# A change to a kernel

A Trainium2 kernel in raw Bass. Each change is traced through the code before it is run; then its result is given, and at the end why.

## The inputs

From the reference program:

~~~python
kernel_name = 'mk_macaron_d1_jaxref_r8_d0baf5'
~~~

The reference program's inputs, by name, type and shape:

~~~text
L0_attn_x: float32 [4, 1024, 128]
L0_attn_w_q12: float32 [128, 256]
L0_attn_w_k12: float32 [128, 256]
L0_attn_w_v: float32 [128, 128]
L0_attn_lambda_q1: float32 [128]
L0_attn_lambda_k1: float32 [128]
L0_attn_lambda_q2: float32 [128]
L0_attn_lambda_k2: float32 [128]
L0_ffn_Wr: float32 [8, 128]
L0_ffn_br: float32 [8]
L0_ffn_W1: float32 [8, 512, 128]
L0_ffn_b1: float32 [8, 512]
L0_ffn_W2: float32 [8, 128, 512]
L0_ffn_b2: float32 [8, 128]
L0_ffn_gamma: float32 [128]
L0_ffn_beta: float32 [128]
~~~

## The kernel

This version passes the check below. Parts that the changes do not touch are left out, as marked.

~~~python
import concourse.bass as bass
from concourse import mybir
from contextlib import ExitStack
F32 = mybir.dt.float32
F32R = mybir.dt.float32r
I32 = mybir.dt.int32
ALU = mybir.AluOpType
ACT = mybir.ActivationFunctionType
AX_X = mybir.AxisListType.X
PE, DVE = mybir.EngineType.PE, mybir.EngineType.DVE
P = 128
class Steps:
# ... lines 13 to 16 left out
    def then(self, ins):
        ins.then_inc(self.sem, 1)
        self.n += 1
        self.eng.wait_ge(self.sem, self.start + self.n)
def macaron_kernel(nc, x_in, w_q12, w_k12, w_v, lq1, lk1, lq2, lk2, Wr, br, W1, b1, W2, b2, gamma, beta, out):
    BATCHES, S, D = x_in.shape
    E, F, _ = W1.shape
    TB = S // P
    NT = BATCHES * TB
    N = BATCHES * S
    FC = F // P
    PAIRS = 2 * TB
# ... lines 29 to 34 left out
    SCALE = float(D) ** -0.25
# ... lines 36 to 43 left out
    with ctx:
        def sb(name, cols, dt=F32, parts=P):
            return ctx.enter_context(nc.sbuf_tensor(name, [parts, cols], dt))
# ... lines 47 to 52 left out
        tgt = sb("tgt", NT * D)
# ... lines 54 to 58 left out
        brb = sb("brb", E)
        brt = sb("brt", E * TB)
        wrT = sb("wrT", E)
        wr = tgt[0:E, 0:D]
        b1r = tgt[0:E * FC, 6 * D:7 * D]
        qkw, wv = sb("qkw", 4 * D), sb("wv", D)
        ident, ones, upper = sb("ident", P), sb("ones", P), sb("upper", P)
# ... lines 66 to 72 stand in the diff
        G = E * TB
        lg, eq, oh1, oh2, cnt, pos, run = (sb(n, G) for n in ("lg", "eq", "oh1", "oh2", "cnt", "pos", "run"))
        first, segm = sb("first", G), sb("segm", G)
        m1, m2, kk, ex, den = (sb(n, TB) for n in ("m1", "m2", "kk", "ex", "den"))
        wts = sb("wts", NT * 2)
        slotf, slot = sb("slotf", 2 * TB), sb("slot", 2 * 2 * TB, I32)
        carry, base = sb("carry", E), sb("base", E)
        carry_i = sb("carry_i", E, I32)
# ... lines 81 to 83 left out
        weights_at = sb("weights_at", SLOTS, I32, parts=1)
        biases_at = sb("biases_at", SLOTS, I32, parts=1)
        row_of = sb("row_of", SLOTS, I32, parts=1)
        padrows = sb("padrows", ROW)
        xh, xl = sb("xh", 2 * P, F32R), sb("xl", 2 * P, F32R)
        zb = sb("zb", PAIRS * D)
        xn = sb("xn", TB * D)
# ... lines 91 to 103 left out
        eidf, offf, roff = (lent(SLOTS)[0:1, :] for _ in range(3))
        raw1, raw2 = scratch[:, 0:E * F], scratch[:, E * F:2 * E * F]
        mx, nb = sb("mx", 2 * TB), sb("nb", 2 * TB)
        l1, l2 = sb("l1", TB), sb("l2", TB)
        r1, r2, cc = sb("r1", TB), sb("r2", TB), sb("cc", TB)
        oT = sb("oT", QG * P)
        sq = oT
        ss, so = sb("ss", TB), sb("so", TB)
        (w_loaded, small_loaded, masks_made, pool_step, dve_step, wT_ps, w_half, w1_sb, w2_sb, wr_ps,
         lam_in, lam_ps, lam_exp, ln_stats, ln_rstd, rows_ready, rows_copied, tgtT_ps, tgtT_sb, logits_ps, lg_read,
         gap_ready, gap_exp, cnt_ready, prefix_ps, slots_ready, table_ready, pads_sent,
         xT_ps, xh_ready, xl_ready, h_ps, h_sb, hT_ps, hT_sb, y_ps, y_sb,
         z_used, xn_ready, xnT_ps, xnT_sb, proj_ps, proj_act, proj_dve,
         v_ps, v_sb, s_ps, nb_ready, p_ready, diff_ready, dT_ps, dT_sb, oT_ps, oT_sb, o_ps, values_added, beta_added,
         ss_ready, so_ready, x_done, stored) = (sem(n) for n in (
            "w_loaded", "small_loaded", "masks_made", "pool_step", "dve_step", "wT_ps", "w_half",
            "w1_sb", "w2_sb", "wr_ps", "lam_in", "lam_ps", "lam_exp", "ln_stats", "ln_rstd", "rows_ready",
            "rows_copied", "tgtT_ps", "tgtT_sb", "logits_ps", "lg_read", "gap_ready", "gap_exp", "cnt_ready",
            "prefix_ps", "slots_ready", "table_ready", "pads_sent", "xT_ps", "xh_ready",
            "xl_ready", "h_ps", "h_sb", "hT_ps", "hT_sb", "y_ps", "y_sb", "z_used", "xn_ready",
            "xnT_ps", "xnT_sb", "proj_ps", "proj_act", "proj_dve", "v_ps", "v_sb",
            "s_ps", "nb_ready", "p_ready", "diff_ready", "dT_ps", "dT_sb", "oT_ps", "oT_sb", "o_ps",
            "values_added", "beta_added", "ss_ready", "so_ready", "x_done", "stored"))
        x_loaded = [sem(f"x_loaded{b}") for b in range(BATCHES)]
        xt_loaded = [sem(f"xt_loaded{r}") for r in range(RING)]
        rows_sent = [sem(f"rows_sent{par}") for par in range(2)]
        went_by = sem("went_by")
        z_loaded = [sem(f"z_loaded{h}") for h in range(2)]
        y_sent = [sem(f"y_sent{r}") for r in range(RING)]
        def cols(t, i, n):
            return t[:, i * n:(i + 1) * n] if isinstance(i, int) else t[:, bass.ds(i * n, n)]
        x_v = x_in.rearrange("b (p j) d -> b p (j d)", p=P)
        out_v = out.rearrange("b (p j) d -> b p (j d)", p=P)
# ... lines 137 to 143 stand in the diff
        xt_v = xt.rearrange("p (r c) -> p r c", r=RING)
        def by_expert(t):
            return t[:, :].rearrange("p (e t) -> p e t", e=E)
        def by_tile(t):
            return t[:, :].rearrange("p (e t) -> p t e", e=E)
        def over_experts(t):
            return t[:, :].unsqueeze(2).broadcast_to([P, TB, E])
        def over_tiles(t):
            return t[:, :].unsqueeze(2).broadcast_to([P, E, TB])
        def expert_offsets(eng, table, step, at, s, n):
            _, values = nc.values_load_multi_w_load_instructions(
                table[0:1, s:s + n] if isinstance(s, int) else table[0:1, bass.ds(s, n)], engines=[eng], min_val=0, max_val=(E - 1) * step,
                skip_runtime_bounds_check_because="VectorE clamps the table to the last expert")
            return {at + i: value for i, value in enumerate(values)}
        N_SMALL = 13
        GROUPS = TB // QG
        def wait_apart(eng, *waits):
            for sem, v in waits:
                eng.wait_ge(sem, v)
            eng.sem_inc(went_by, 1)
        block = ctx.enter_context(nc.Block())
        @block.sync
        def _(sp):
            for b in range(BATCHES):
                sp.dma_start(x[:, b * TB * D:(b + 1) * TB * D], x_v[b]).then_inc(x_loaded[b], 16)
            sp.dma_start(raw2.rearrange("d (e f) -> d e f", e=E), W2.rearrange("e d f -> d e f")).then_inc(w_loaded, 16)
            def experts(p):
                if p == 0:
                    sp.wait_ge(masks_made, 1)
# ... lines 173 to 178 left out
                for par in range(2):
                    sp.wait_ge(rows_sent[par], 16 * PAIRS * BATCHES // 2 * (p + 1))
# ... lines 181 to 214 left out
        def _(pool):
            steps = Steps(pool, pool_step)
# ... lines 217 to 219 left out
            pool.memset(nhalf[:, :], -0.5)
# ... lines 221 to 223 left out
            pool.iota(dest[:, :], [[2 * S, BATCHES], [2, TB], [1, 2]], base=0, channel_multiplier=2 * TB)
            pool.iota(base[:, :], [[REGION, E]], base=0, channel_multiplier=0, allow_small_or_imprecise_dtypes=True)
            pool.iota(first[:, :], [[-1, E], [0, TB]], base=E, channel_multiplier=0, allow_small_or_imprecise_dtypes=True)
            pool.iota(tile128[:, :], [[P, NT]], base=0, channel_multiplier=0, allow_small_or_imprecise_dtypes=True)
            steps.then(pool.iota(sidx[:, :], [[1, SLOTS]], base=0, channel_multiplier=0, allow_small_or_imprecise_dtypes=True))
            pool.affine_select(out=ident[:, :], in_=ident[:, :], compare_op=ALU.not_equal, fill=1.0, base=0,
                               pattern=[[-1, P]], channel_multiplier=1)
            pool.affine_select(out=upper[:, :], in_=upper[:, :], compare_op=ALU.is_gt, fill=0.0, base=0,
                               pattern=[[1, P]], channel_multiplier=-1)
            pool.iota(padrows[:, D:ROW].bitcast(I32), [[0, 1]], base=2 * N, channel_multiplier=1)
            steps.then(pool.affine_select(out=by_expert(segm), in_=by_expert(segm), compare_op=ALU.not_equal, fill=0.0, base=0,
                                          pattern=[[0, E], [1, TB]], channel_multiplier=0))
            pool.nop().then_inc(masks_made, 1)
# ... lines 237 to 243 stand in the diff
                    xb = x[:, b * TB * D:(b + 1) * TB * D].rearrange("p (j d) -> p j d", j=TB)
                    pool.tensor_tensor(xb, xb, betab[:, :].unsqueeze(1).broadcast_to([P, TB, D]), ALU.add).then_inc(beta_added, 1)
            def scatter(p, b, par, tiles=range(TB)):
                if tiles[0] == 0:
                    wait_apart(pool, (slots_ready, BATCHES * p + b + 1), (rows_copied, BATCHES * p + b + 1))
                for j in tiles:
                    for k in range(2):
                        pool.indirect_dma_start(rows, bass.IndirectOffsetOnAxis(slot_v[:, par, j, k:k + 1], 0),
                                                rowbuf_v[:, par, j, k, :], None).then_inc(rows_sent[par], 16)
            def experts(p):
                def send(lap, r):
                    wait_apart(pool, (y_sb, SLOTS * p + lap * RING + r + 1))
                    pool.indirect_dma_start(results, bass.IndirectOffsetOnAxis(xt_v[:, r, D:ROW].bitcast(I32), 0),
# ... lines 257 to 261 left out
            def value_scale(b, g):
                pool.wait_ge(ss_ready, GROUPS * b + g + 1)
                part = slice(g * QG, (g + 1) * QG)
                steps.then(pool.tensor_scalar(so[:, part], ss[:, part], OUT_GAIN / D, OUT_GAIN * EPS, ALU.mult, ALU.add))
                steps.then(pool.tensor_tensor(so[:, part], so[:, part], nhalf[:, 0:QG], ALU.pow))
                pool.tensor_tensor(so[:, part], so[:, part], r1[:, part], ALU.mult).then_inc(so_ready, 1)
# ... lines 268 to 296 left out
            scatter(1, BATCHES - 2, 0, range(TB // 2, TB))
            scatter(1, BATCHES - 1, 1)
            add_beta(1)
            experts(1)
            for b in range(BATCHES):
                rstd(4 * BATCHES + b)
        @block.scalar
        def _(act):
            act.dma_start(wr[:, :], Wr).then_inc(small_loaded, 16)
            act.dma_start(brb[:, :], br.partition_broadcast(P)).then_inc(small_loaded, 16)
            act.dma_start(qkw[:, 0:2 * D], w_q12).then_inc(small_loaded, 16)
            act.dma_start(qkw[:, 2 * D:4 * D], w_k12).then_inc(small_loaded, 16)
            act.dma_start(wv[:, :], w_v).then_inc(small_loaded, 16)
            for i, l in enumerate((lq1, lk1, lq2, lk2)):
                act.dma_start(lamv[:, i:i + 1], l.rearrange("(d a) -> d a", a=1)).then_inc(small_loaded, 16)
            act.dma_start(gammab[:, :], gamma.partition_broadcast(P)).then_inc(small_loaded, 16)
            act.dma_start(betab[:, :], beta.partition_broadcast(P)).then_inc(small_loaded, 16)
            act.dma_start(bias_v[:, :, FC:BIAS], b2.partition_broadcast(P)).then_inc(small_loaded, 16)
            act.dma_start(b1r, b1.rearrange("e (c f) -> (e c) f", f=P)).then_inc(small_loaded, 16)
            act.dma_start(raw1.rearrange("f (g d) -> f g d", d=D), W1.rearrange("e (c f) d -> f (e c) d", f=P)).then_inc(w_loaded, 16)
            def weights(experts):
                for g in experts:
                    act.wait_ge(wT_ps, 2 * g + 1)
# ... lines 320 to 325 stand in the diff
                act.activation(rowbuf_v[:, par, :, 1, 0:D], rb, ACT.Copy)
                act.activation(cols(tgt, b, TB * D).rearrange("p (j d) -> p j d", j=TB), rb, ACT.Copy).then_inc(rows_copied, 1)
            def copy_tgtT(a, i):
                act.wait_ge(tgtT_ps, 2 * a + i + 1)
                act.activation(tgtT[:, i * 512:(i + 1) * 512], bank(7), ACT.Copy).then_inc(tgtT_sb, 1)
# ... lines 331 to 364 left out
            def copy_v(b, i):
                act.wait_ge(v_ps, 2 * b + i + 1)
                act.activation(v[:, i * 512:(i + 1) * 512], bank(7), ACT.Copy).then_inc(v_sb, 1)
# ... lines 368 to 376 left out
            def squares(b, g):
                act.wait_ge(o_ps, GROUPS * b + g + 1)
                for q in range(QG):
                    i = g * QG + q
# ... lines 381 to 387 stand in the diff
                        act.wait_ge(nb_ready, 2 * t + m + 1)
                        if m == 0 and t >= 3:
                            act.wait_ge(dT_ps, t - 2)
                        if m == 1 and t >= 2:
                            act.wait_ge(diff_ready, t - 1)
                        act.activation(pp, banks[:, 2 * m * 512:(2 * m + 2) * 512], ACT.Exp,
                                       bias=nb[:, 2 * i + m:2 * i + m + 1], scale=SCALE,
                                       accum_out=ll[:, i:i + 1]).then_inc(p_ready, 1)
                last, after = b > 0, b < BATCHES - 1
                a = BATCHES + b - 1
                for i in range(TB):
                    probabilities(i)
                    if last and i == 0:
                        dT_copy(b - 1, TB - 1)
                    if last and i == 2:
                        o_copy(b - 1, 1)
                    if last and i == 3:
                        squares(b - 1, 1)
                    if i >= 2:
# ... lines 407 to 419 stand in the diff
                    copy_proj(b + 1)
# ... lines 421 to 446 stand in the diff
            def three(o, ah, al, bh, bl):
                pe.matmul(o, ah, bh, start=True, stop=False)
                pe.matmul(o, ah, bl, start=False, stop=False)
                return pe.matmul(o, al, bh, start=False, stop=True)
            def small_weights():
                pe.wait_ge(masks_made, 1)
                pe.wait_ge(small_loaded, 16 * N_SMALL)
                pe.transpose(bank(4, 0, E), wr[:, :], ident[0:E, 0:E])
                pe.transpose(bank(4, E, E + E * FC), b1r, ident[0:E * FC, 0:E * FC]).then_inc(wr_ps, 1)
            def weights(experts):
                pe.wait_ge(w_loaded, 32)
                for g in experts:
                    if g >= 2:
                        pe.wait_ge(w1_sb, g - 1)
                        pe.wait_ge(w2_sb, g - 1)
# ... lines 462 to 464 left out
                    ins.then_inc(wT_ps, 1)
                    for c in range(FC):
                        k = g * FC + c
                        ins = pe.transpose(bank(2 + g % 2, c * P, (c + 1) * P), raw2[:, k * P:(k + 1) * P], ident[:, :])
                    ins.then_inc(wT_ps, 1)
            def turn_rows(a, par, i):
                pe.wait_ge(rows_ready, a + 1)
                if i:
                    pe.wait_ge(tgtT_sb, 2 * a + 1)
                for j in range(4):
                    ins = pe.transpose(bank(7, j * P, (j + 1) * P), rowbuf_v[:, par, 4 * i + j, 0, 0:D], ident[:, :])
                ins.then_inc(tgtT_ps, 1)
            def logits(a):
                pe.wait_ge(tgtT_sb, 2 * a + 2)
                lo = bank(7, 0, G).rearrange("p (e t) -> p e t", e=E)
                for j in range(TB):
                    ins = pe.matmul(lo[:, :, j], tgtT[:, j * P:(j + 1) * P], wrT[:, :], start=True, stop=True)
                ins.then_inc(logits_ps, 1)
# ... lines 483 to 486 left out
            def route(a, par):
                for i in range(2):
                    turn_rows(a, par, i)
                logits(a)
                prefix(a)
# ... lines 492 to 548 left out
            def turn_xn(b):
                pe.wait_ge(xn_ready, b + 1)
                if b:
                    pe.wait_ge(dT_sb, TB * b - 2)
                for t in range(TB):
                    ins = pe.transpose(bank(4 + t // 4, (t % 4) * P, (t % 4 + 1) * P), xn[:, t * D:(t + 1) * D], ident[:, :])
                ins.then_inc(xnT_ps, 1)
            def project(b):
                pe.wait_ge(xnT_sb, b + 1)
                for m in range(8):
# ... lines 559 to 561 left out
                    elif b:
                        pe.wait_ge(p_ready, 2 * TB * b - 1 + m // 2)
                    pe.matmul(bank(m % 4), qkw[:, (m // 2) * D:(m // 2 + 1) * D], xnT[:, h], start=True, stop=True).then_inc(proj_ps, 1)
            def project_v(b, i):
                if i:
                    pe.wait_ge(v_sb, 2 * b + 1)
# ... lines 568 to 587 left out
            def values(b, g, half):
                if half == 0:
                    pe.wait_ge(dT_sb, TB * b + (g + 1) * QG)
                    pe.wait_ge(v_sb, 2 * b + 2)
# ... lines 592 to 603 left out
            def attention(b):
                last, after = b > 0, b < BATCHES - 1
                a = BATCHES + b - 1
                pe.wait_ge(proj_act, 4 * b + 4)
                pe.wait_ge(proj_dve, 4 * b + 4)
                for i in range(TB):
                    scores(b, i)
                    if last and i == 0:
                        turn(b - 1, TB - 1)
                    if last and i in (1, 2):
                        values(b - 1, 1, i - 1)
                    if last and i == 3:
                        turn_back(b - 1, 1)
                        if b > 1:
                            pe.wait_ge(slots_ready, a)
                    if i >= 2:
                        turn(b, i - 2)
                    if i in (3, 4):
# ... lines 622 to 640 stand in the diff
                    pe.wait_ge(lg_read, a + 1)
                    prefix(a)
            small_weights()
            for b in range(BATCHES):
                route(b, b % 2)
                if 0 < b < 3:
                    weights(range((b - 1) * E // 2, b * E // 2))
            pe.wait_ge(lam_in, 1)
            pe.matmul(bank(5, 0, 2), ones[:, :], lamp[:, :], start=True, stop=True).then_inc(lam_ps, 1)
            pe.wait_ge(w1_sb, E)
            pe.wait_ge(w2_sb, E)
# ... lines 652 to 654 left out
            turn_xn(0)
            project(0)
            for b in range(BATCHES):
                attention(b)
            turn(BATCHES - 1, TB - 1)
            for half in range(2):
                values(BATCHES - 1, 1, half)
            turn_back(BATCHES - 1, 1)
            pe.wait_ge(slots_ready, 2 * BATCHES - 1)
            route(2 * BATCHES - 1, 1)
            pe.wait_ge(table_ready, 2)
            experts(1)
        @block.vector
        def _(dve):
            steps = Steps(dve, dve_step)
            def small_weights():
                dve.wait_ge(wr_ps, 1)
                dve.tensor_copy(wrT[:, :], bank(4, 0, E))
                dve.tensor_copy(bias_v[:, :, 0:FC], bank(4, E, E + E * FC).rearrange("p (e c) -> p e c", e=E))
                dve.tensor_copy(by_expert(brt), over_tiles(brb))
                dve.tensor_copy(carry[:, :], base[:, :])
                dve.tensor_scalar(gammab[:, :], gammab[:, :], 0.5, None, ALU.mult)
                dve.tensor_scalar(betab[:, :], betab[:, :], 0.5, None, ALU.mult)
                dve.tensor_tensor(lamp[:, 0:1], lamv[:, 0:1], lamv[:, 1:2], ALU.mult)
                dve.tensor_tensor(lamp[:, 1:2], lamv[:, 2:3], lamv[:, 3:4], ALU.mult).then_inc(lam_in, 1)
            def weights(experts):
                for g in experts:
                    dve.wait_ge(w_half, g + 1)
                    dve.tensor_tensor(w1l[:, g * F:(g + 1) * F], bank(g % 2), w1h[:, g * F:(g + 1) * F].bitcast(F32),
                                      ALU.subtract).then_inc(w1_sb, 1)
            def minus_lambda():
                dve.wait_ge(lam_exp, 1)
                steps.then(dve.tensor_tensor(nlam[:, :], lame[:, 1:2], lame[:, 0:1], ALU.subtract))
                steps.then(dve.tensor_scalar(nlam[:, :], nlam[:, :], -LAMBDA_INIT, None, ALU.add))
            def linked(ins):
                ins.then_inc(dve_step, 1)
                steps.n += 1
                wait_apart(dve, (dve_step, steps.start + steps.n))
            def tile_stats(st, src, tiles=range(TB)):
                for j in tiles:
                    ins = dve.bn_stats(st[:, j * 6:(j + 1) * 6], src(j))
                return ins
            def batch_stats(st, n):
# ... lines 698 to 708 stand in the diff
                return xn[:, j * D:(j + 1) * D]
            def x_stats(b, n):
                if n:
# ... lines 712 to 723 stand in the diff
            def choose(a):
                dve.wait_ge(lg_read, a + 1)
                for m, oh in ((m1, oh1), (m2, oh2)):
                    steps.then(dve.tensor_reduce(m[:, :], by_tile(lg), AX_X, ALU.max))
                    steps.then(dve.tensor_tensor(by_tile(eq), by_tile(lg), over_experts(m), ALU.is_equal))
                    steps.then(dve.tensor_tensor(eq[:, :], eq[:, :], first[:, :], ALU.mult))
                    steps.then(dve.tensor_reduce(kk[:, :], by_tile(eq), AX_X, ALU.max))
                    steps.then(dve.tensor_tensor(by_tile(oh), by_tile(eq), over_experts(kk), ALU.is_equal))
                    if oh is oh1:
                        steps.then(dve.scalar_tensor_tensor(lg[:, :], oh1[:, :], -3.0e38, lg[:, :], ALU.mult, ALU.add))
# ... lines 734 to 740 stand in the diff
                steps.then(dve.reciprocal(den[:, :], den[:, :]))
                dve.tensor_copy(w[:, :, 0], den[:, :])
                dve.tensor_tensor(w[:, :, 1], ex[:, :], den[:, :], ALU.mult)
                dve.wait_ge(prefix_ps, a + 1)
                steps.then(dve.tensor_tensor_scan(run[:, :], segm[:, :], bank(7, G, 2 * G), 0.0, ALU.mult, ALU.add))
                steps.then(dve.tensor_tensor(pos[:, :], run[:, :], bank(7, G, 2 * G), ALU.subtract))
                steps.then(dve.tensor_tensor(pos[:, :], pos[:, :], bank(7, 0, G), ALU.add))
                steps.then(dve.tensor_tensor(by_expert(pos), by_expert(pos), over_tiles(carry), ALU.add))
                steps.then(dve.tensor_tensor(carry[:, :], carry[:, :], by_expert(run)[:, :, TB - 1], ALU.add))
                sv = slotf[:, :].rearrange("p (t k) -> p t k", k=2)
                for k, oh in enumerate((oh1, oh2)):
# ... lines 752 to 759 stand in the diff
            def table():
                dve.tensor_copy(carry_i[:, :], carry[:, :])
                steps.then(dve.tensor_tensor(carry[:, :], carry[:, :], base[:, :], ALU.subtract))
                c1 = cmp1[:, :].rearrange("p (e t) -> p e t", e=E)
                steps.then(dve.tensor_tensor(c1, carry[0:1, :].unsqueeze(2).broadcast_to([1, E, NT]),
                                             tile128[:, :].unsqueeze(1).broadcast_to([1, E, NT]), ALU.is_gt))
                steps.then(dve.tensor_reduce(ntile[:, :], c1, AX_X, ALU.add))
                steps.then(dve.tensor_tensor_scan(tend[:, :], onesE[:, :], ntile[:, :], 0.0, ALU.mult, ALU.add))
# ... lines 768 to 770 left out
                steps.then(dve.tensor_reduce(eidf[:, :], c2, AX_X, ALU.add))
                steps.then(dve.tensor_tensor(c2, c2, ntile[:, :].unsqueeze(1).broadcast_to([1, SLOTS, E]), ALU.mult))
                steps.then(dve.tensor_reduce(offf[:, :], c2, AX_X, ALU.add))
                steps.then(dve.tensor_tensor(offf[:, :], sidx[:, :], offf[:, :], ALU.subtract))
                steps.then(dve.tensor_scalar(offf[:, :], offf[:, :], float(P), None, ALU.mult))
                steps.then(dve.scalar_tensor_tensor(roff[:, :], eidf[:, :], float(REGION), offf[:, :], ALU.mult, ALU.add))
                dve.tensor_scalar(row_of[:, :], roff[:, :], float(E * REGION), None, ALU.min)
                dve.tensor_scalar(weights_at[:, :], eidf[:, :], float(E - 1), float(F), ALU.min, ALU.mult)
                steps.then(dve.tensor_scalar(biases_at[:, :], eidf[:, :], float(E - 1), float(BIAS), ALU.min, ALU.mult))
                dve.tensor_copy(carry[:, :], base[:, :]).then_inc(table_ready, 1)
            def experts(p):
                def later(s, n):
                    return p > 0 or not isinstance(s, int) or s >= n
                def x_rest(s, u):
                    g, k = SLOTS * p + s, u % 2
                    dve.wait_ge(xh_ready, g + 1)
                    dve.tensor_tensor(xl[:, k * P:(k + 1) * P], bank(k, 0, P), xh[:, k * P:(k + 1) * P].bitcast(F32),
                                      ALU.subtract).then_inc(xl_ready, 1)
                def relu(s, u):
# ... lines 790 to 793 left out
                    for c in range(FC):
                        ins = dve.tensor_scalar(hT[:, k * F + c * P:k * F + (c + 1) * P], bank(4 + k, c * P, (c + 1) * P),
                                                biases[:, c:][:, bass.ds(b_at[u], 1)], 0.0, ALU.add, ALU.max)
                    ins.then_inc(hT_sb, 1)
                def add_b2(s, u):
# ... lines 799 to 803 left out
                    dve.tensor_tensor(ys[:, r * D:(r + 1) * D], bank(6 + k, 0, D), biases[:, FC:][:, bass.ds(b_at[u], D)], ALU.add).then_inc(y_sb, 1)
# ... lines 805 to 825 left out
            def merge_tiles(p, b, tiles):
                h = tiles[0] * 2 // TB
                dve.wait_ge(z_loaded[h], 16 * (BATCHES * p + b + 1))
                def w(j, k):
                    c = (b * TB + j) * 2 + k
                    return wts[:, c:c + 1]
                for j in tiles:
                    c = (b * TB + j) * D
                    ins = dve.scalar_tensor_tensor(xn_tile(j), zb[:, 2 * j * D:(2 * j + 1) * D], w(j, 0), tgt[:, c:c + D], ALU.mult, ALU.add)
                steps.then(ins)
                for j in tiles:
                    ins = dve.scalar_tensor_tensor(xn_tile(j), zb[:, (2 * j + 1) * D:(2 * j + 2) * D], w(j, 1), xn_tile(j), ALU.mult, ALU.add)
                if (tiles[-1] + 1) * 2 % TB == 0:
                    ins.then_inc(z_used, 1)
                    dve.wait_ge(z_used, 2 * (BATCHES * p + b) + h + 1)
                else:
                    steps.then(ins)
                return tile_stats(st_r, xn_tile, tiles)
            def merge_center(n):
                dve.wait_ge(ln_stats, n + 1)
                for j in range(TB):
                    ins = dve.scalar_tensor_tensor(xn_tile(j), xn_tile(j), mv[n % 2][:, j, 0:1], gammab[:, :], ALU.subtract, ALU.mult)
                steps.then(ins)
            def merge_add(p, b, n):
                dve.wait_ge(ln_rstd, n + 1)
                dve.wait_ge(beta_added, BATCHES * p + b + 1)
                for j in range(TB):
                    xj = x_tile(b)(j)
                    ins = dve.scalar_tensor_tensor(xj, xn_tile(j), rs[n % 2][:, j:j + 1], xj, ALU.mult, ALU.add)
                if p:
                    ins.then_inc(x_done, 1)
                    dve.wait_ge(x_done, b + 1)
                else:
                    steps.then(ins)
            def merge(p, b, n):
                for h in range(2):
                    ins = merge_tiles(p, b, range(h * TB // 2, (h + 1) * TB // 2))
                linked(ins)
# ... lines 864 to 871 stand in the diff
                    dve.tensor_copy(qk[:, m * 512:(m + 1) * 512], bank(m % 4)).then_inc(proj_dve, 1)
            def add_values(b, g):
                dve.wait_ge(so_ready, GROUPS * b + g + 1)
                for q in range(QG):
                    i = g * QG + q
                    xi = x_tile(b)(i)
                    ins = dve.scalar_tensor_tensor(xi, bank(6, q * P, (q + 1) * P), so[:, i:i + 1], xi, ALU.mult, ALU.add)
                ins.then_inc(values_added, 1)
                dve.wait_ge(values_added, GROUPS * b + g + 1)
            def attention(b, n):
                def maxima(i):
                    for m in range(2):
# ... lines 884 to 886 left out
                        dve.tensor_scalar(nb[:, c], mx[:, c], -SCALE, None, ALU.mult).then_inc(nb_ready, 1)
                def difference(i):
# ... lines 889 to 892 left out
                    steps.then(dve.tensor_scalar(cc[:, c], l1[:, c], r2[:, c], nlam[:, 0:1], ALU.mult, ALU.mult))
                    pp = p1[(TB * b + i) % 3]
                    dve.scalar_tensor_tensor(pp, p2[i % 2], cc[:, c], pp, ALU.mult, ALU.add).then_inc(diff_ready, 1)
                last, after = b > 0, b < BATCHES - 1
                a = BATCHES + b - 1
                for i in range(TB):
# ... lines 899 to 925 stand in the diff
                    choose(a)
                if after:
                    copy_proj(b + 1, (1, 3))
                difference(TB - 1)
                if after:
                    copy_proj(b + 1, (5, 7))
                add_values(b, 0)
                if last:
                    place(a, b - 1)
                return n
            for b in range(2):
                dve.wait_ge(x_loaded[b], 16)
# ... lines 938 to 944 stand in the diff
                if 0 < b < 3:
                    weights(range((b - 1) * E // 2, b * E // 2))
            minus_lambda()
            table()
            experts(0)
# ... lines 950 to 963 stand in the diff
                merge(1, b, n + 1 + b)
_INS = ['L0_attn_x', 'L0_attn_w_q12', 'L0_attn_w_k12', 'L0_attn_w_v', 'L0_attn_lambda_q1', 'L0_attn_lambda_k1',
        'L0_attn_lambda_q2', 'L0_attn_lambda_k2', 'L0_ffn_Wr', 'L0_ffn_br', 'L0_ffn_W1', 'L0_ffn_b1', 'L0_ffn_W2',
        'L0_ffn_b2', 'L0_ffn_gamma', 'L0_ffn_beta']
# ... lines 968 to 985 left out
~~~

## The check

Each version is built for the chip and then run in the instruction-level simulator with its race detector on. The run must end, and the outputs must be finite and agree with the reference within bounds. A version can fail by a data race, a semaphore race, a deadlock, NaN or inf, wrong values, a read of memory that it has not written, or a refusal by the build. The simulator fills memory that was never written with NaN and refuses most reads of bytes that still belong to an earlier tile. The race detector takes semaphore waits and drains, with what follows from them, as order. Queue order serves between TensorE's matmuls and transposes, except in the row-tile case below; on another engine it does not order a compute instruction's write after an earlier compute instruction's read, whatever the distance. It also counts as data races, when nothing orders them, two engines on one PSUM bank and 32-partition quadrant, reads included; two matmuls from different row tiles of one tiling mode into one bank and quadrant; and two Pool instructions in which different Q7 cores both read or both write the same 16 partitions, the cores being counted from each operand's start partition. A wait on an engine's compute instruction covers its earlier compute instructions. Most reads of SBUF or PSUM bytes last written under another tensor's name are refused, padding included.

## Change 1, to the kernel above

~~~diff
--- before.py
+++ after.py
@@ -66,7 +66,7 @@
         lamv, lamp, lame, nlam = sb("lamv", 4), sb("lamp", 2), sb("lame", 2), sb("nlam", 1)
         nhalf = sb("nhalf", TB)
         st_x, st_r = sb("st_x", TB * 6), sb("st_r", TB * 6)
-        mv2, rs2 = sb("mv", 2 * TB * 2), sb("rs", 2 * TB)
+        mv2, rs2, nm2 = sb("mv", 2 * TB * 2), sb("rs", 2 * TB), sb("nm", 2 * TB)
         rowbuf = sb("rowbuf", 2 * TB * 2 * ROW)
         dest = sb("dest", NT * 2, I32)
         tgtT = sb("tgtT", TB * P)
@@ -137,7 +137,7 @@
         results_v = results.rearrange("(b p j) d -> b p (j d)", p=P, b=BATCHES)
         rowbuf_v = rowbuf[:, :].rearrange("p (a j k r) -> p a j k r", a=2, j=TB, k=2)
         mv = [mv2[:, i * 2 * TB:(i + 1) * 2 * TB].rearrange("p (j c) -> p j c", c=2) for i in range(2)]
-        rs = [rs2[:, i * TB:(i + 1) * TB] for i in range(2)]
+        rs, nm = ([t[:, i * TB:(i + 1) * TB] for i in range(2)] for t in (rs2, nm2))
         bias_v = biases[:, :].rearrange("p (e c) -> p e c", e=E)
         dest_v = dest[:, :].rearrange("p (t k) -> p t k", k=2)
         slot_v = slot[:, :].rearrange("p (a j k) -> p a j k", a=2, k=2)
@@ -237,7 +237,9 @@
             def rstd(n):
                 wait_apart(pool, (ln_stats, n + 1))
                 steps.then(pool.tensor_scalar(rs[n % 2], mv[n % 2][:, :, 1], EPS, 0.0, ALU.add, ALU.add))
-                pool.tensor_tensor(rs[n % 2], rs[n % 2], nhalf[:, :], ALU.pow).then_inc(ln_rstd, 1)
+                steps.then(pool.tensor_tensor(rs[n % 2], rs[n % 2], nhalf[:, :], ALU.pow))
+                steps.then(pool.tensor_tensor(nm[n % 2], mv[n % 2][:, :, 0], rs[n % 2], ALU.mult))
+                pool.tensor_scalar(nm[n % 2], nm[n % 2], -1.0, 0.0, ALU.mult, ALU.add).then_inc(ln_rstd, 1)
             def add_beta(p):
                 pool.wait_ge(rows_ready, BATCHES * (p + 1))
                 for b in range(BATCHES):
@@ -320,6 +322,19 @@
                     act.activation(w1h[:, g * F:(g + 1) * F], bank(g % 2), ACT.Copy).then_inc(w_half, 1)
                     act.wait_ge(wT_ps, 2 * g + 2)
                     act.activation(w2T[:, g * F:(g + 1) * F], bank(2 + g % 2), ACT.Copy).then_inc(w2_sb, 1)
+            def normalise(dst, b, n):
+                act.wait_ge(ln_rstd, n + 1)
+                for j in range(TB):
+                    c = (b * TB + j) * D
+                    ins = act.activation(dst(j), x[:, c:c + D], ACT.Identity, scale=rs[n % 2][:, j:j + 1], bias=nm[n % 2][:, j:j + 1])
+                return ins
+            def make_rows(p, b, n):
+                par, sent = b % 2, BATCHES // 2 * p + b // 2
+                if sent:
+                    act.wait_ge(rows_sent[par], 16 * PAIRS * sent)
+                normalise(lambda j: rowbuf_v[:, par, j, 0, 0:D], b, n).then_inc(rows_ready, 1)
+            def make_xn(b, n):
+                normalise(lambda j: xn[:, j * D:(j + 1) * D], b, n).then_inc(xn_ready, 1)
             def copy_rows(p, b, par):
                 act.wait_ge(rows_ready, BATCHES * p + b + 1)
                 rb = rowbuf_v[:, par, :, 0, 0:D]
@@ -381,7 +396,7 @@
                     ins = act.activation(sq[:, q * D:(q + 1) * D], bank(6, q * P, (q + 1) * P), ACT.Square,
                                          scale=r1[:, i:i + 1], accum_out=ss[:, i:i + 1])
                 ins.then_inc(ss_ready, 1)
-            def attention(b):
+            def attention(b, n):
                 def probabilities(i):
                     t = TB * b + i
                     for m, (pp, ll) in enumerate(((p1[t % 3], l1), (p2[t % 2], l2))):
@@ -407,13 +422,17 @@
                         dT_copy(b, i - 2)
                     if i in (3, 4):
                         copy_v(b, i - 3)
+                    if last and i == 5:
+                        make_rows(1, b - 1, n + after)
+                    if after and i == 6:
+                        make_xn(b + 1, n + after + last)
+                    if last and i == 6:
+                        copy_tgtT(a, 0)
+                if last:
+                    copy_tgtT(a, 1)
                 o_copy(b, 0)
-                if last:
-                    copy_tgtT(a, 0)
                 if after:
                     copy_xnT(b + 1)
-                if last:
-                    copy_tgtT(a, 1)
                 squares(b, 0)
                 dT_copy(b, TB - 2)
                 if after:
@@ -421,26 +440,31 @@
                 if last:
                     gap(a)
                     copy_rows(1, b - 1, (b - 1) % 2)
-            def route(p, b, par):
+                return n + 2 * after + last
+            def route(p, b, par, n):
+                make_rows(p, b, n)
                 copy_rows(p, b, par)
                 for i in range(2):
                     copy_tgtT(BATCHES * p + b, i)
                 gap(BATCHES * p + b)
             for b in range(BATCHES):
-                route(0, b, b % 2)
+                route(0, b, b % 2, b)
                 if 0 < b < 3:
                     weights(range((b - 1) * E // 2, b * E // 2))
             act.wait_ge(lam_ps, 1)
             act.activation(lame[:, :], bank(5, 0, 2), ACT.Exp).then_inc(lam_exp, 1)
             experts(0)
+            n = BATCHES + 1
+            make_xn(0, n)
             copy_xnT(0)
             copy_proj(0)
-            for b in range(BATCHES):
-                attention(b)
+            n += 1
+            for b in range(BATCHES):
+                n = attention(b, n)
             dT_copy(BATCHES - 1, TB - 1)
             o_copy(BATCHES - 1, 1)
             squares(BATCHES - 1, 1)
-            route(1, BATCHES - 1, 1)
+            route(1, BATCHES - 1, 1, n)
             experts(1)
         @block.tensor
         def _(pe):
@@ -622,19 +646,17 @@
                         project_v(b, i - 3)
                     if i in (6, 7):
                         values(b, 0, i - 6)
+                    if last and i in (6, 7):
+                        pe.wait_ge(v_sb, 2 * b + 2)
+                        turn_rows(a, (b - 1) % 2, i - 6)
                 if last:
-                    pe.wait_ge(v_sb, 2 * b + 2)
-                    turn_rows(a, (b - 1) % 2, 0)
+                    logits(a)
                 if after:
                     turn_xn(b + 1)
-                if last:
-                    turn_rows(a, (b - 1) % 2, 1)
                 turn_back(b, 0)
                 if after:
                     pe.wait_ge(xnT_sb, b + 2)
                 turn(b, TB - 2)
-                if last:
-                    logits(a)
                 if after:
                     project(b + 1)
                 if last:
@@ -698,11 +720,6 @@
                 for j in range(TB):
                     ins = dve.bn_aggr(mv[n % 2][:, j, :], st[:, j * 6:(j + 1) * 6])
                 ins.then_inc(ln_stats, 1)
-            def normalise(dst, src, n):
-                dve.wait_ge(ln_rstd, n + 1)
-                for j in range(TB):
-                    ins = dve.tensor_scalar(dst(j), src(j), mv[n % 2][:, j, 0:1], rs[n % 2][:, j:j + 1], ALU.subtract, ALU.mult)
-                return ins
             def x_tile(b):
                 return lambda j: x[:, (b * TB + j) * D:(b * TB + j + 1) * D]
             def xn_tile(j):
@@ -712,12 +729,6 @@
                     dve.wait_ge(ln_stats, n)
                 linked(tile_stats(st_x, x_tile(b)))
                 batch_stats(st_x, n)
-            def make_rows(p, b, n):
-                par, sent = b % 2, BATCHES // 2 * p + b // 2
-                if sent:
-                    dve.wait_ge(rows_sent[par], 16 * PAIRS * sent)
-                normalise(lambda j: rowbuf_v[:, par, j, 0, 0:D], x_tile(b), n)
-                dve.tensor_copy(rowbuf_v[:, par, :, :, D].bitcast(I32), dest_v[:, b * TB:(b + 1) * TB, :]).then_inc(rows_ready, 1)
             def read_logits(a):
                 dve.wait_ge(logits_ps, a + 1)
                 dve.tensor_tensor(lg[:, :], bank(7, 0, G), brt[:, :], ALU.add).then_inc(lg_read, 1)
@@ -734,7 +745,10 @@
                 dve.tensor_tensor(cnt[:, :], oh1[:, :], oh2[:, :], ALU.add).then_inc(cnt_ready, 1)
                 dve.tensor_tensor(ex[:, :], m2[:, :], m1[:, :], ALU.subtract).then_inc(gap_ready, 1)
             def place(a, b):
-                par = b % 2
+                par, sent = b % 2, a // 2
+                if sent:
+                    dve.wait_ge(rows_sent[par], 16 * PAIRS * sent)
+                dve.tensor_copy(rowbuf_v[:, par, :, :, D].bitcast(I32), dest_v[:, b * TB:(b + 1) * TB, :])
                 dve.wait_ge(gap_exp, a + 1)
                 steps.then(dve.tensor_scalar(den[:, :], ex[:, :], 1.0, None, ALU.add))
                 w = wts[:, b * 2 * TB:(b + 1) * 2 * TB].rearrange("p (t k) -> p t k", k=2)
@@ -752,8 +766,7 @@
                     steps.then(dve.tensor_tensor(eq[:, :], oh[:, :], pos[:, :], ALU.mult))
                     steps.then(dve.tensor_reduce(sv[:, :, k], by_tile(eq), AX_X, ALU.add))
                 dve.tensor_copy(slot[:, par * 2 * TB:(par + 1) * 2 * TB], slotf[:, :]).then_inc(slots_ready, 1)
-            def route(p, b, n):
-                make_rows(p, b, n)
+            def route(p, b):
                 read_logits(BATCHES * p + b)
                 choose(BATCHES * p + b)
                 place(BATCHES * p + b, b)
@@ -864,8 +877,6 @@
                 batch_stats(st_r, n)
                 merge_center(n)
                 merge_add(p, b, n)
-            def make_xn(b, n):
-                normalise(xn_tile, x_tile(b), n).then_inc(xn_ready, 1)
             def copy_proj(b, ms):
                 for m in ms:
                     dve.wait_ge(proj_ps, 8 * b + m + 1)
@@ -899,27 +910,22 @@
                     maxima(i)
                     if i:
                         difference(i - 1)
-                    if after and i in (0, 1):
-                        merge_tiles(0, b + 1, range(2 * i, 2 * i + 2))
+                    if after and i == 0:
+                        merge_tiles(0, b + 1, range(TB // 2))
+                    if after and i == 1:
+                        linked(merge_tiles(0, b + 1, range(TB // 2, TB)))
+                        batch_stats(st_r, n)
                     if after and i == 2:
-                        linked(merge_tiles(0, b + 1, range(4, TB)))
-                        batch_stats(st_r, n)
+                        merge_center(n)
                     if after and i == 3:
-                        merge_center(n)
+                        merge_add(0, b + 1, n)
+                        n += 1
                     if last and i == 4:
                         add_values(b - 1, 1)
-                    if after and i == 4:
-                        merge_add(0, b + 1, n)
+                        x_stats(b - 1, n)
                         n += 1
-                    if last and i == 5:
-                        x_stats(b - 1, n)
                     if after and i == 5:
-                        x_stats(b + 1, n + last)
-                    if last and i == 6:
-                        make_rows(1, b - 1, n)
-                        n += 1
-                    if after and i == 6:
-                        make_xn(b + 1, n)
+                        x_stats(b + 1, n)
                         n += 1
                 if last:
                     read_logits(a)
@@ -938,7 +944,7 @@
                 x_stats(b, b)
             small_weights()
             for b in range(BATCHES):
-                route(0, b, b)
+                route(0, b)
                 if b < 2:
                     dve.wait_ge(x_loaded[b + 2], 16)
                     x_stats(b + 2, b + 2)
@@ -950,14 +956,13 @@
             n = BATCHES
             merge(0, 0, n)
             x_stats(0, n + 1)
-            make_xn(0, n + 1)
             copy_proj(0, (1, 3, 5, 7))
             n += 2
             for b in range(BATCHES):
                 n = attention(b, n)
             add_values(BATCHES - 1, 1)
             x_stats(BATCHES - 1, n)
-            route(1, BATCHES - 1, n)
+            route(1, BATCHES - 1)
             table()
             experts(1)
             for b in range(BATCHES):
~~~

### Trace

1. Hunks in order.
 - Line 66: new SBUF `nm`, 2*TB fp32 columns.
 - Line 137: `rs` and `nm` slices.
 - Line 237: Pool `rstd` gains `nm = -mean*rs`; `ln_rstd` moves to the last op.
 - Line 320: ACT gains `normalise`, `make_rows`, `make_xn`. They read `x`, `rs`, `nm`, write `rowbuf` k=0 and `xn`, wait `ln_rstd` and `rows_sent`, and increment `rows_ready` and `xn_ready`.
 - Lines 381-440: ACT attention and route take `n`; `copy_tgtT(a, 0)` moves to i=6.
 - Line 622: PE `turn_rows` (bank 7) moves to i=6,7; `logits` moves earlier.
 - Lines 698-712: DVE loses `normalise` and `make_rows`.
 - Lines 734-766: `place` writes the `dest` column and waits `rows_sent`; route loses `make_rows`.
 - Lines 864-963: DVE `make_xn` is removed; merge and stats steps move earlier.

2. `nm`: two slices of 8 columns, 64 bytes per partition. In `rstd`, each dependent Pool op is separated by `steps.then`, and operands are SBUF fp32. `x*rs + (-mean*rs)` equals `(x-mean)*rs` up to rounding. An ACTIVATE computes func(scale*in+bias), with per-partition pointers allowed. Legal.

3. Do the indices `n` agree (BATCHES=4, TB=8)? DVE merges at 4 and runs `x_stats(0,5)`; ACT runs `make_xn(0,5)`. Attention 0 starts at 6: DVE merge 6, x_stats(1,7); ACT `n+after+last` = 7, returns 8. Attention 1: merge 8, x_stats(0,9), x_stats(2,10); ACT uses 9 and 10, returns 11. Attention 2: merge 11, then 12 and 13. Attention 3 (14): x_stats(2,14); ACT uses 14, returns 15. The final route uses 15 on both. They agree.

4. Can Pool overwrite `rs[n%2]`/`nm[n%2]` at n+2 while ACT still reads n? `x_stats(2,2)` follows `read_logits(0)`, which waits `logits_ps`, downstream of `rows_ready` 1. Stats 7 follow `copy_proj(0)`, downstream of `xn_ready` 1. Stats 11 follow `read_logits` of attention 1, downstream of make_rows 9. Stats 17 follow make_rows 15 the same way. The same chains cover `mv`, since ACT's read follows `ln_rstd`. Ordered.

5. `rowbuf`: `a // 2` equals `2*p + b//2`, so `place` waits for the same count as before. The next scatter on that parity needs `slots_ready` and `rows_copied`, both after their engines' `rows_sent` waits, so no later increment can meet either wait. The `dest` column precedes the `slots_ready` increment on DVE, and `scatter` waits on it. Closed.

6. `x`: ACT reads follow `ln_rstd`, hence DVE's writes. `add_beta` waits `rows_ready` 4 or 8, now incremented after ACT's reads. `add_values(b, 0)` waits `so_ready`, downstream of ACT's later `squares`. Ordered.

7. Mid-attention progress: ACT i=5 needs x_stats(b-1), issued by DVE at i=4. ACT i=6 needs x_stats(b+1), issued at i=5 after `difference(4)`, which needs only ACT's i=4 work. PE at i=7 waits `tgtT_sb` 2a+1, which ACT supplies at i=6 after PE's i=6 `turn_rows`. No cycle appears in printed lines; Pool's sequence is left out. Bank 7 was last read by `copy_v`, covered by `pe.wait_ge(v_sb, 2 * b + 2)`.

8. Moved merge: range(0,4) gives h=0 and 8%8=0, so `z_used` increments; range(4,8) gives h=1 and 16%8=0. Two increments per batch, matching `2*(BATCHES*p+b)+h+1`. `merge_center` still waits `ln_stats` n+1.

9. Removed DVE `make_rows`: which orders left with it? DVE formerly ran `small_weights()` and then `route(0,0,0)`, whose make_rows incremented `rows_ready`. `small_weights` begins `dve.wait_ge(wr_ps, 1)` and writes `wrT`, `bias_v`, `brt`. So `rows_ready` 1 used to imply that PE had transposed `wr` and `b1r` and that `wrT` was written.

10. What does `rows_ready` 1 imply now? ACT `make_rows(0,0,0)` has sent=0, so it waits only `ln_rstd` 1. That comes from Pool `rstd(0)` after `ln_stats` 1, from `x_stats(0,0)`, which DVE issues before `small_weights()`. On the printed lines neither `wr_ps` nor `small_loaded` is behind it.

11. Who touches `tgt` then? `wr = tgt[0:E, 0:D]` and `b1r = tgt[0:E * FC, 6 * D:7 * D]`. They are filled by ACT-issued DMAs and read by PE after `pe.wait_ge(small_loaded, 16 * N_SMALL)`. `copy_rows(0,0,0)` waits `rows_ready` 1, its own increment, then writes `cols(tgt, 0, TB * D)`, columns 0 to 8D, covering both regions. ACT's queue issued those DMAs but never waits for their completion before this write. The first ACT wait on PE, `tgtT_ps` in `copy_tgtT`, comes after `copy_rows`. So the tgt write is unordered with the DMA writes and with the two PE transposes: a data race.

12. Second place: PE `logits(0)` reads `wrT` after only `tgtT_sb` 2, from ACT. `wrT` is written by DVE in `small_weights`. The old link through `rows_ready` is gone, and `turn_rows(0,0,0)` waits only `rows_ready`. PE's own order puts its transpose first, but DVE's `tensor_copy(wrT, bank(4,0,E))` is not ordered before the matmul read. This is another race. Timing probably has the copy done first, so a refused read of memory not yet written is less likely than a detector report.

13. Could an omitted line restore the order in step 11? Omitted Pool lines surround `rstd` calls. A Pool wait on `wr_ps`, or on a later increment behind it, before `rstd(0)` would be needed, and none is printed. `copy_rows` and ACT's start are printed without such a wait.

14. Forecast: indices, scatter counts and double buffers hold. The lost link from `small_weights` to `rows_ready` leaves `tgt` and then `wrT` unordered in batch 0. The `tgt` write against PE's reads of `wr`/`b1r` should be met first, as a data race whatever the actual timing.

Verdict before the run: it fails with a data race (chance of passing: 6 in 100).

### Result

The version failed with a data race.

~~~text
RaceCondition: Single-core race (core 0)
WRITE(tgt) without proper synchronization with prior op WRITE(tgt) that updates small_loaded to 16, but this WRITE only waited on small_loaded >= 0. The prior op is SDMA packets on HWDGE queue of Activation (qActDynamicHW) engines 0,1,2,3,4,5,6,7 (#0 on engine 0).
Prior Instruction I-1837 : ACT DMACopy out=[dt.float32@tgt_set:[[4096, 8], [1, 128]]] in=[dt.float32@in_L0_ffn_Wr_dram_set:[[128, 8], [1, 128]]] queue=qActDynamicHW mode=Copy oob_is_err=True cce_op=AluOpType.bypass single_packet=False ant_dge_precooked=True  update:S[small_loaded]+=16
Current Instruction I-1862 : ACT Activation out=[dt.float32@tgt_set:[[4096, 128], [1, 1024]]] in=[dt.float32@rowbuf_set:[[4128, 128], [258, 8], [1, 128]], 0, 1, 0] func=ActivationFunctionType.Copy  update:S[rows_copied]++1
~~~

## Trying a fix

Step 11 found this fault: current I-1862 is ACT's `copy_rows` activation, prior I-1837 ACT's `Wr` DMA into `wr`, and `small_loaded` >= 0 means no wait. The repair must put `small_weights`, whose last increment is `lam_in`, before `rows_ready` 1; that also cures step 12.

~~~diff
--- before.py
+++ after.py
@@ -448,4 +448,5 @@
                     copy_tgtT(BATCHES * p + b, i)
                 gap(BATCHES * p + b)
+            act.wait_ge(lam_in, 1)
             for b in range(BATCHES):
                 route(0, b, b % 2, b)
~~~

`lam_in` 1 follows `wr_ps` 1, hence all of `small_loaded` and both PE transposes, so the `tgt` write is ordered. Through `rows_ready` PE's read of `wrT` and, through `logits_ps`, VectorE's read of `brt` follow too. VectorE reaches `small_weights` without ACT's rows, so no cycle appears. The remaining risk is a second fault in the moved attention steps, whose Pool order is left out. Chance of passing: 83 in 100.

The patched version failed with a data race.

~~~text
PsumBankConflict: PSUM bank conflict (core 0): PE WRITE(banks) and the earlier DVE READ(banks) both use PSUM bank 7, partitions 0-31, and nothing orders them: the earlier instruction is DVE instruction #62 and engine PE is only synchronized with DVE instructions through #54. Two engines may not access one 2048-byte PSUM bank within the same 32-partition quadrant at the same time, reads included and whether or not their bytes overlap (here partitions 0-127 on DVE and 0-127 on PE): the bank is one single-ported RAM per partition and the hardware does not arbitrate. On trn2 the NEFF runs to completion and NRT reports TRAINIUM_NC_ERROR_TYPE_PSUM_COLLISION (NRT_EXEC_COMPLETED_WITH_ERR, code 1004), a colliding read can return corrupted data and a colliding Activation or DVE write is mostly dropped; measured for every pairing of a PE write, an Activation read or write and a DVE read or write in one block, clean across quadrants and across banks. Order the two with a semaphore wait, or put them on different banks. (neuron-cc's scheduler fences such pairs, in a pass concourse does not run; Ti
~~~

### A second try, on top of the first

The first race is gone; another that it hid shows. The message, cut at its end, has PE writing bank 7 after DVE's read #62, with PE synchronized only through #54. By a likely count, `ex` in `choose(0)` is #54 and the first `pos` addition in `place(0)`, from `bank(7, 0, G)`, is #62. ACT's `gap(0)` waits `gap_ready` 1, then its moved `make_rows(0, 1, 1)` increments `rows_ready` to 2 and PE's `turn_rows(1, 1, 0)` writes bank 7. Before the change DVE made that increment, after `place(0)`. PE must wait for `slots_ready` `a`, incremented after `place`'s last bank read. PE's `route` is the place: the final route already has that wait, and so does attention from `b` = 2.

~~~diff
--- before.py
+++ after.py
@@ -511,4 +511,6 @@
                 pe.matmul(bank(7, G, 2 * G), ones[:, :], cnt[:, :], start=True, stop=True).then_inc(prefix_ps, 1)
             def route(a, par):
+                if a:
+                    pe.wait_ge(slots_ready, a)
                 for i in range(2):
                     turn_rows(a, par, i)
~~~

`place(a - 1)` increments `slots_ready` to `a` after all its bank 7 reads, and needs only `prefix(a - 1)`, `gap(a - 1)` and earlier scatters, all issued before PE's wait; so no cycle. The next increment needs `prefix(a)`, after the wait, so the count is safe. Attention 1 follows the table and has all four. A further lost link in the moved attention steps or left-out lines remains possible. Chance of passing: 77 in 100.

The patched version passed the check.

The pass confirms both orders together; the patched version was not run on a chip. The patch cures both faults and keeps the change's moves. ACT's first rows now wait for `small_weights`, and `turn_rows` in PE's `route` for the previous `place`; both orders also held before the change. In the last route the new wait repeats `slots_ready` 7. Try 1's "must" is too strong for the reported pair: `act.wait_ge(wr_ps, 1)` would order it. The second try's "PE must wait" is too strong as well: a wait by ACT on the same `slots_ready` count before `make_rows` would also order the bank. No run tested the `wrT` order alone.

## Why change 1 failed

The rule comes from the message, and the Trainium skill's DMA page agrees: the completion semaphore orders a DMA's write before a later access to the same bytes, and issue on the same queue does not. Before change 1, DVE ran `small_weights()`, with `dve.wait_ge(wr_ps, 1)`, ahead of the `rows_ready` increment that `copy_rows` waits for.

A chip could be harmed. Either the DMA lands over residual rows, or ACT destroys `wr` or `b1r` before PE transposes them. Whether timing would show it is not run.

The second rule is the Trainium skill's PSUM page: two engines may not use one bank and quadrant at once, reads included, so the order has to reach past the earlier engine's last access to the bank.

The trace in hindsight. The forecast was right. Step 11 decided it, with step 10 showing that `ln_rstd` 1 carries no `small_loaded` wait. Step 14 is false in "against PE's reads of `wr`/`b1r` should be met first": the reported pair is ACT's write against the DMA's write of `wr`, which step 11 had also named. Steps 9 and 14 took `small_weights` for the only lost link. `rows_ready` `a + 1` had also followed `place(a - 1)` in the first routes, no step checked bank 7 there, and the second run met a race on it. The `wrT` race of step 12 is real by the code, but no run reported it; the patched version closes it with `act.wait_ge(lam_in, 1)`, which also orders DVE's read of `brt`. The first result settles step 13's doubt about left-out Pool lines for `tgt`.

To carry over. When the instructions that increment a semaphore move to another engine, list everything the old engine had waited for or finished before that increment, and check each consumer for it, including buffers that alias a DMA destination and PSUM banks reused on the next trip.
